# A change to a kernel

A Trainium2 kernel in raw Bass. Each change is traced through the code before it is run; then its result is given, and at the end why.

## The inputs

The reference program's inputs, by name, type and shape:

~~~text
x: float32 [4, 256, 256]
fside_BxSxS_0: float32 [4, 256, 256]
cond_512: float32 [4, 64]
L0_cond_w: float32 [256]
L0_cond_u: float32 [256]
L0_ffn_w_router: float32 [256]
L0_ffn_wq: float32 [256, 2048]
L0_ffn_bq: float32 [2048]
L0_ffn_wk: float32 [256, 1024]
L0_ffn_bk: float32 [1024]
L0_ffn_wv: float32 [256, 1024]
L0_ffn_bv: float32 [1024]
L0_ffn_wo: float32 [2048, 256]
L0_ffn_w_gate: float32 [256, 1024]
L0_ffn_w_up: float32 [256, 1024]
L0_ffn_w_down: float32 [1024, 256]
L0_ffn_ln1_w: float32 [256]
L0_ffn_ln2_w: float32 [256]
L1_cond_w: float32 [256]
L1_cond_u: float32 [256]
L1_ffn_gate_w: float32 [256, 64]
L1_ffn_bias: float32 [64]
L1_ffn_w_gate: float32 [64, 256, 96]
L1_ffn_w_up: float32 [64, 256, 96]
L1_ffn_w_down: float32 [64, 96, 256]
L1_ffn_ws_gate: float32 [256, 96]
L1_ffn_ws_up: float32 [256, 96]
L1_ffn_ws_down: float32 [96, 256]
L2_cond_w: float32 [256]
L2_cond_u: float32 [256]
L2_ffn_gate_w: float32 [8, 256]
L2_ffn_w_up: float32 [704, 256]
L2_ffn_w_gate: float32 [704, 256]
L2_ffn_w_down: float32 [256, 704]
L2_ffn_up_A: float32 [8, 16, 256]
L2_ffn_up_B: float32 [8, 704, 16]
L2_ffn_gate_A: float32 [8, 16, 256]
L2_ffn_gate_B: float32 [8, 704, 16]
L2_ffn_down_A: float32 [8, 16, 704]
L2_ffn_down_B: float32 [8, 256, 16]
L3_cond_w: float32 [256]
L3_cond_u: float32 [256]
L3_ffn_w_gating: float32 [2, 256, 1024]
L3_ffn_w_linear: float32 [1024, 256]
~~~

## The kernel

This version passes the check below. Parts that the changes do not touch are left out, as marked.

~~~python
from contextlib import ExitStack
import numpy as np
import concourse.bass as bass
import concourse.mybir as mybir
F32, BF16, U32, I32, I16 = (mybir.dt.float32, mybir.dt.bfloat16, mybir.dt.uint32, mybir.dt.int32, mybir.dt.int16)
ALU = mybir.AluOpType
ACT = mybir.ActivationFunctionType
AX = mybir.AxisListType
P = 128
B, T, C = 4, 256, 256
N = B * T
CT = C // P
NT = N // P
TD = 64
LAYERS = 4
CHUNK = 512
NCH = N // CHUNK
TOP = T // 8
HD, NH, NKV = 128, 16, 8
QK = NH + NKV
F0 = 1024
F0T = F0 // P
PICKED = -3e38
NOWHERE = 3e38
E1, K1, F1, G1, KG1 = 64, 6, 96, 8, 4
CAP = 2 * (2 * 128 * K1 // E1)
SLOTS = E1 * CAP
ST = SLOTS // P
GE = 8
NG = E1 // GE
GS = GE * CAP
GT = GS // P
ROW = C + E1
XRING = 12
LOW = -1e30
E2, R2, H2 = 8, 16, 704
# ... lines 37 to 39 left out
F3T = F3 // P
E4_MIN = 2.0 ** -6
E4_NAN = 2.0 ** 119.15
K_ID, K_IOTA, K_DESC = 0, P, P + N
K_CAUS = K_DESC + N
K_TAB = K_CAUS + P
TABW = 192
K_JM = K_TAB + 2 * TABW
K_BB = K_JM + TOP
K_EM = K_BB + 1
K_W = K_EM + ST * E1
V_W, V_U, V_WR, V_LN1, V_LN2 = 0, 8, 16, 18, 20
V_N = 22
def build(nc, I, out):
    ctx = ExitStack()
    with ctx:
        def sb(name, shape, dt=F32):
            return ctx.enter_context(nc.sbuf_tensor(name, shape, dt))
        sems = {}
        def S(name):
            if name not in sems:
                sems[name] = ctx.enter_context(nc.semaphore(name))
            return sems[name]
        xT, kT, ekT, ekvT, cT = (sb(n, [P, CT, N]) for n in ("xT", "kT", "ekT", "ekvT", "cT"))
        ratio = [sb(f"ratio{i}", [P, CT, N]) for i in range(2)]
        wA, wB, wC, wD = (sb(n, [P, CT, N]) for n in ("wkv_a", "wkv_b", "wkv_c", "wkv_d"))
# ... lines 66 to 72 left out
        AC = 25780
        arena = sb("arena", [P, AC])
        bank = [ctx.enter_context(nc.psum_tensor(f"bank{i}", [P, CHUNK], F32)) for i in range(8)]
        scratch = nc.dram_tensor("token_rows", [N + 1, ROW], F32, kind="Internal").ap()
        slotd = nc.dram_tensor("slot_tokens", [E1, CAP], F32, kind="Internal").ap()
        ident = const[:, K_ID:K_ID + P]
# ... lines 79 to 85 left out
        def at(off, *dims, rows=P):
            n = int(np.prod(dims))
            assert off + n <= AC, (off, dims)
            v = arena[0:rows, off:off + n]
            if len(dims) == 2:
                v = v.rearrange("p (a b) -> p a b", b=dims[1])
            if len(dims) == 3:
                v = v.rearrange("p (a b c) -> p a b c", b=dims[1], c=dims[2])
            return v
# ... lines 95 to 117 left out
        GW = GE * (2 * CT * F1 + C)
# ... lines 119 to 129 left out
        PW = 3 * GT * C // 2
# ... lines 131 to 149 left out
        aup, aga = at(2816, CT, P), at(3072, CT, P)
# ... lines 151 to 153 left out
        o = 10240
        zu, zg = at(o, N), at(o + N, N); lbuf = [at(o + 512 * i, 512) for i in range(8)]; o += 4096
        mt2, cw2 = at(o - 2048, N, rows=2 + 2 * E2), at(o - 1024, N, rows=2)
        m1b, m2b, c1b, c2b = (at(o + N * i, N) for i in range(4)); o += 4 * N
        zu1, zud, zg1, zgd = (at(o + N * i, N) for i in range(4)); o += 4 * N
        lg2, v82, i82, i82f = (at(o + 64 * i, NT, E2) for i in range(4)); o += 256
        oh2 = at(o, NT, 2 + 2 * E2); o += NT * (2 + 2 * E2)
        spread2 = at(2 * GW, 2, P, rows=2 + 2 * E2)
        s2 = at(o, 16, rows=2); gw2 = at(o + 16, CT, E2); o += 32
        wl3 = at(o, F3T * C // 2).bitcast(BF16).rearrange("p (a b) -> p a b", b=C); o += F3T * C // 2
        assert o <= AC, o
        c8 = at(0, N).bitcast(BF16).rearrange("p (a b) -> p a b", a=CT)
        mg3 = at(1024, CT, N)
        tmp3 = at(3072, CT, N)
        o = 10240
        g3 = [at(o + 256 * i, 256).bitcast(BF16) for i in range(2)]; o += 512
        gg3 = [at(o + 256 * i, 256).bitcast(BF16) for i in range(2)]; o += 512
        u3 = [at(o + 256 * i, 256).bitcast(BF16) for i in range(2)]; o += 512
        a3 = at(o, 256).bitcast(BF16); e3 = at(o + 256, 256).bitcast(BF16); b3 = at(o + 512, 256).bitcast(BF16)
        n3 = at(o + 768, 256).bitcast(BF16); o += 1024
        q3 = [at(o + 256 * i, 256).bitcast(BF16) for i in range(3)]; o += 768
        y3 = [at(o + 256 * i, 256).bitcast(BF16) for i in range(2)]; o += 512
        r3 = [at(o + 512 * i, 512) for i in range(2)]; o += 1024
        block = ctx.enter_context(nc.Block())
        def l2bufs(it):
            return lbuf[0], lbuf[1], lbuf[3 + (it % 2)], lbuf[2], lbuf[5 + (it % 2)], lbuf[7]
# ... lines 180 to 201 left out
            def experts(g):
                if g >= 2:
                    sp.wait_ge(S("ffn1_done"), g - 1)
                r = ring[g % 2]
                e = slice(g * GE, (g + 1) * GE)
                sp.dma_start(r["g"], I["w_gate1"][:, e, :]).then_inc(S(f"ring{g % 2}_in"), 16)
                sp.dma_start(r["u"], I["w_up1"][:, e, :]).then_inc(S(f"ring{g % 2}_in"), 16)
                sp.dma_start(r["d"], I["w_down1"][:, e, :]).then_inc(S(f"ring{g % 2}_in"), 16)
# ... lines 210 to 245 left out
        def _(pool):
            steps = [0]
            def step(ins):
                steps[0] += 1
                ins.then_inc(S("pool_step"), 1)
                pool.wait_ge(S("pool_step"), steps[0])
            g = nc.gpsimd
            def wkv_num(l):
                pool.wait_ge(S("num_scans"), l + 1)
                step(g.tensor_tensor(wA[:], wA[:], wB[:], ALU.add))
                step(g.tensor_tensor(wA[:], wA[:], ekvT[:], ALU.subtract))
                pool.wait_ge(S("euk_ready"), l + 1)
                step(g.tensor_tensor(wB[:], wD[:], kT[:], ALU.mult))
                g.tensor_tensor(wA[:], wA[:], wB[:], ALU.add).then_inc(S("num_ready"), 1)
            wkv_num(0)
            wkv_num(1)
            pool.wait_ge(S("scatter0_done"), 4)
            pool.wait_ge(S("x1_ready"), 4)
            g.memset(zrow, 0.0).then_inc(S("zrow_ready"), 1)
            for j in range(2):
                pool.wait_ge(S("shg_ready"), j + 1)
                pool.wait_ge(S("shu_read"), j + 1)
                cc = slice(j * CHUNK, (j + 1) * CHUNK)
                g.tensor_tensor(shh[:, cc], shh[:, cc], shg[:, cc], ALU.mult).then_inc(S("shh_ready"), 1)
            pool.wait_ge(S("toki_ready"), 1)
            pool.wait_ge(S("rows_out"), 48)
            for t in range(ST):
                if t >= XRING:
                    pool.wait_ge(S("xgT_done"), (t - XRING) // GT + 1)
                    pool.wait_ge(S("wslot_ready"), 1)
                g.indirect_dma_start(xg[:, t % XRING, :], None, scratch[:, :],
                                     bass.IndirectOffsetOnAxis(ap=toki[:, t:t + 1].bitcast(U32), axis=0)
                                     ).then_inc(S(f"gather{t // GT % 4}"), 16)
            wkv_num(2)
            wkv_num(3)
            for it in range(NCH * H2T):
                ch, f = divmod(it, H2T)
                fw = H2W[f]
                su, t1, c1, t2, c2, mix = l2bufs(it)
                cc = slice(ch * CHUNK, (ch + 1) * CHUNK)
                pool.wait_ge(S("h2_ready"), 2 * it + 1)
                g.tensor_tensor(c1[0:fw], t1[0:fw], c1b[0:fw, cc], ALU.mult).then_inc(S("ch_ready"), 1)
                pool.wait_ge(S("h2_ready"), 2 * it + 2)
                g.tensor_tensor(c2[0:fw], t2[0:fw], c2b[0:fw, cc], ALU.mult).then_inc(S("ch_ready"), 1)
                pool.wait_ge(S("ch_ready"), 3 * it + 2)
                if it >= 1:
                    pool.wait_ge(S("down2_done"), it)
                g.tensor_tensor(mix[0:fw], c1[0:fw], c2[0:fw], ALU.add).then_inc(S("ch_ready"), 1)
        @block.scalar
        def _(act):
            steps = [0]
            def step(ins):
                steps[0] += 1
                ins.then_inc(S("act_step"), 1)
                act.wait_ge(S("act_step"), steps[0])
            s = nc.scalar
            def euk(l):
                act.wait_ge(S("euk_arg"), l + 1)
                s.activation(wD[:], wD[:], ACT.Exp).then_inc(S("euk_ready"), 1)
            def den_guess(l):
                act.wait_ge(S("den_ready"), l + 1)
                step(s.activation(ratio[l % 2][:], wC[:], ACT.Ln))
                s.activation(ratio[l % 2][:], ratio[l % 2][:], ACT.Exp, scale=-1.0).then_inc(S("guess_ready"), 1)
            def gate(l):
                for ct in range(CT):
                    if l == 0:
                        act.wait_ge(S("x_in"), 16)
                    else:
                        act.wait_ge(S(f"x{l}_ready"), 2 * ct + 2 if l < 3 else 4)
                    s.activation(cT[:, ct, :], xT[:, ct, :], ACT.Sigmoid).then_inc(S("sig_ready"), 1)
            act.wait_ge(S("vecs_in"), 16)
            step(s.activation(dw[:], vecs[:, V_W:V_W + 8], ACT.Exp))
            s.activation(dw[:], dw[:], ACT.Exp, scale=-1.0).then_inc(S("dw_ready"), 1)
            act.wait_ge(S("tsum_ready"), 1)
            s.activation(tf[:], tsum[:], ACT.Exp, scale=-1.0).then_inc(S("tfe_ready"), 1)
            act.wait_ge(S("kc_ready"), 1)
            s.activation(ekT[:], wA[:], ACT.Exp).then_inc(S("ek_ready"), 1)
            euk(0)
            gate(0)
# ... lines 325 to 369 left out
            for g in range(NG):
                for ct in range(CT):
                    act.wait_ge(S("xgT_done"), g + 1)
                    if g >= 2:
                        act.wait_ge(S("gu1_done"), g - 1)
                    s.copy(xgT[g % 2][:, ct, :], bank[6 + ct][:, 0:GS]).then_inc(S("xgT_ready"), 1)
                act.wait_ge(S("gu1_done"), g + 1)
                if g >= 1:
                    act.wait_ge(S("h1_ready"), g)
                s.activation(sg1, bank[4][0:F1, 0:GS], ACT.Silu).then_inc(S("sg1_ready"), 1)
                if g in (2, 5):
                    euk(2 if g == 2 else 3)
                if g in (4, 7):
                    den_guess(2 if g == 4 else 3)
                for ct in range(CT):
                    act.wait_ge(S("ffn1_done"), g + 1)
                    if g >= 1:
                        act.wait_ge(S("outtr_done"), g)
                    s.copy(outT1[:, ct, :], bank[6 + ct][:, 0:GS]).then_inc(S("outT_ready"), 1)
            gate(2)
            act.wait_ge(S("shift2"), 1)
            s.activation(cw2, cw2, ACT.Exp).then_inc(S("exp2"), 1)
            for it in range(NCH * H2T):
                fw = H2W[it % H2T]
                su, t1, c1, t2, c2, mix = l2bufs(it)
                bu = bank[2 * (it % 2)]
                for k in range(2):
                    act.wait_ge(S(("first2_done", "second2_done")[k]), it + 1)
                    if 2 * it + k >= 1:
                        act.wait_ge(S("h2_ready"), 2 * it + k)
                    s.activation(su[0:fw], bu[0:fw, :], ACT.Silu).then_inc(S("silu2"), 1)
            gate(3)
            for it in range(NCH * F3T):
                act.wait_ge(S("gu3_done"), it + 1)
                if it >= 2:
                    act.wait_ge(S("prod3"), it - 1)
                step(s.copy(g3[it % 2], bank[2 * (it % 2)][:]))
                s.copy(u3[it % 2], bank[2 * (it % 2) + 1][:]).then_inc(S("u3_ready"), 1)
                s.activation(gg3[it % 2], g3[it % 2], ACT.Gelu_apprx_tanh).then_inc(S("gelu3"), 1)
                if it % F3T == F3T - 1:
                    for ct in range(CT):
# ... lines 411 to 415 left out
        def _(dve):
            steps = [0]
            def step(ins):
                steps[0] += 1
                ins.then_inc(S("dve_step"), 1)
                dve.wait_ge(S("dve_step"), steps[0])
            v = nc.vector
            def den_scans(l):
                for ct in range(CT):
                    for b in range(B):
                        d = dec[:, 2 * l + ct, b:b + 1].to_broadcast([P, T])
                        x = ekT[:, ct, b * T:(b + 1) * T]
                        v.tensor_tensor_scan(wC[:, ct, b * T:(b + 1) * T], d, x, 0.0, ALU.mult, ALU.add)
                        last = v.tensor_tensor_scan(back(wD, ct, b), d, back(ekT, ct, b), 0.0, ALU.mult, ALU.add)
                step(last)
                step(v.tensor_tensor(wC[:], wC[:], wD[:], ALU.add))
                for ct in range(CT):
                    last = v.tensor_scalar(wD[:, ct, :], kT[:, ct, :], vecs[:, V_U + 2 * l + ct:V_U + 2 * l + ct + 1], 30.0,
                                           ALU.add, ALU.min)
                last.then_inc(S("euk_arg"), 1)
            def back(buf, ct, b):
                return buf[:, ct, b * T:(b + 1) * T][:, ::-1]
            def num_scans(l):
                for ct in range(CT):
                    for b in range(B):
                        d = dec[:, 2 * l + ct, b:b + 1].to_broadcast([P, T])
                        v.tensor_tensor_scan(wA[:, ct, b * T:(b + 1) * T], d, ekvT[:, ct, b * T:(b + 1) * T], 0.0, ALU.mult, ALU.add)
                        last = v.tensor_tensor_scan(back(wB, ct, b), d, back(ekvT, ct, b), 0.0, ALU.mult, ALU.add)
                last.then_inc(S("num_scans"), 1)
            def den(l):
                step(v.tensor_tensor(wC[:], wC[:], ekT[:], ALU.subtract))
                dve.wait_ge(S("euk_ready"), l + 1)
                step(v.tensor_tensor(wC[:], wC[:], wD[:], ALU.add))
                v.tensor_scalar(wC[:], wC[:], 1e-8, None, ALU.max).then_inc(S("den_ready"), 1)
            def newton(l):
                y = ratio[l % 2][:]
                dve.wait_ge(S("guess_ready"), l + 1)
                step(v.tensor_tensor(wC[:], wC[:], y, ALU.mult))
                step(v.scalar_tensor_tensor(wC[:], wC[:], -2.0, y, ALU.add, ALU.mult))
            def quotient(l):
                dve.wait_ge(S("num_ready"), l + 1)
                for b in range(B):
                    last = v.scalar_tensor_tensor(ratio[l % 2][:, :, b * T:(b + 1) * T], wA[:, :, b * T:(b + 1) * T],
                                                  nosc[:, b:b + 1], wC[:, :, b * T:(b + 1) * T], ALU.mult, ALU.mult)
                last.then_inc(S("ratio_ready"), 1)
                dve.wait_ge(S("ratio_ready"), l + 1)
            def cond(l):
                for ct in range(CT):
                    dve.wait_ge(S("sig_ready"), 2 * l + ct + 1)
                    v.tensor_tensor(cT[:, ct, :], cT[:, ct, :], ratio[l % 2][:, ct, :], ALU.mult).then_inc(S("c_ready"), 1)
# ... lines 466 to 511 left out
            def sumsq(x, c):
                step(v.tensor_tensor(sq, x, x, ALU.mult))
                step(v.reduce_sum(col0[:, c:c + 1], sq, AX.X))
                v.tensor_scalar(col0[:, c:c + 1], col0[:, c:c + 1], 1.0 / C, 1e-6, ALU.mult, ALU.add).then_inc(S("ssq0"), 1)
# ... lines 516 to 644 left out
            def slot_weights(h):
                for t in range(4):
                    dve.wait_ge(S(f"gather{t}"), 16 * GT * (h + 1))
                if h == 0:
                    dve.wait_ge(S("shdown_done"), 1)
                step(v.tensor_tensor(wsel, xg[:, :, C:ROW], emask[:, h * XRING:(h + 1) * XRING, :], ALU.mult))
                v.reduce_sum(wslot[:, h * XRING:(h + 1) * XRING], wsel, AX.X).then_inc(S("wslot_ready"), 1)
                dve.wait_ge(S("wslot_ready"), h + 1)
            slot_weights(0)
            for g in range(NG):
# ... lines 655 to 660 left out
                if g >= 2:
                    dve.wait_ge(S("scat1_done"), (g - 1) * GT)
                for t in range(GT):
                    i = g * GT + t
                    v.tensor_scalar(st1[g % 2][:, t, :], iota, tokf[:, i:i + 1], None, ALU.is_equal).then_inc(S("st1_ready"), 1)
                dve.wait_ge(S("outtr_done"), g + 1)
                for t0, t1_, bk in ((0, 2, 4), (2, 3, 5)):
                    n = t1_ - t0
                    i = g * GT + t0
                    v.tensor_tensor(outw[:, t0:t1_, :], bank[bk][:, 0:n * C].rearrange("p (a c) -> p a c", a=n),
                                    wslot[:, i:i + n].unsqueeze(2).to_broadcast([P, n, C]), ALU.mult).then_inc(S("out1_ready"), 1)
                dve.wait_ge(S("out1_ready"), 2 * g + 2)
                for s_ in range(2):
                    step(v.tensor_copy(part1[g % 2][:, s_, :, :], outw))
                    step(v.tensor_tensor(outw, outw, part1[g % 2][:, s_, :, :], ALU.subtract))
                v.tensor_copy(part1[g % 2][:, 2, :, :], outw).then_inc(S("part1_ready"), 1)
                dve.wait_ge(S("part1_ready"), g + 1)
                if g == 1:
                    den_scans(2)
                if g == 2:
                    num_scans(2)
                if g == 3:
                    den(2)
                if g == 4:
                    newton(2)
                    quotient(2)
                    den_scans(3)
                if g == 5:
                    num_scans(3)
                if g == 6:
                    den(3)
            for i in range(4):
                ct, ch = divmod(i, 2)
                if i == 0:
                    dve.wait_ge(S("scat1_done"), ST)
                xx = xT[:, ct, ch * CHUNK:(ch + 1) * CHUNK]
                v.tensor_tensor(xx, xx, bank[i][:], ALU.add).then_inc(S("x2_ready"), 1)
            cond(2)
            dve.wait_ge(S("logit2_done"), 1)
# ... lines 700 to 717 left out
                                     ident[0:2 + 2 * E2, 2 + k * E2:2 + (k + 1) * E2].unsqueeze(2).to_broadcast([2 + 2 * E2, E2, R2]))
            last.then_inc(S("mt2_ready"), 1)
            dve.wait_ge(S("mt2_ready"), 1)
            vt = mt2[0:2, :].rearrange("p (b t) -> p b t", b=B)
            ct2 = cw2.rearrange("p (b t) -> p b t", b=B)
            step(v.reduce_max(s2[:, 0:B], vt, AX.X))
            v.tensor_tensor(ct2, vt, s2[:, 0:B].unsqueeze(2).to_broadcast([2, B, T]), ALU.subtract).then_inc(S("shift2"), 1)
            for i in range(4):
                k, j = divmod(i, 2)
                dve.wait_ge(S("mb2_done"), i + 1)
                last = v.tensor_scalar((m1b, m2b)[k][:, j * CHUNK:(j + 1) * CHUNK], bank[i][:], 2.0, None, ALU.mult)
                last.then_inc(S("mb2_ready"), 1)
            dve.wait_ge(S("exp2"), 1)
            step(v.reduce_sum(s2[:, B:2 * B], ct2, AX.X))
            step(v.reciprocal(s2[:, B:2 * B], s2[:, B:2 * B]))
            v.tensor_tensor(ct2, ct2, s2[:, B:2 * B].unsqueeze(2).to_broadcast([2, B, T]), ALU.mult).then_inc(S("cw2_ready"), 1)
            for i in range(4):
                z, j = divmod(i, 2)
                dve.wait_ge(S("z2_done"), i + 1)
                last = v.tensor_copy((zu, zg)[z][:, j * CHUNK:(j + 1) * CHUNK], bank[4 + i][:])
                last.then_inc(S("z2_read"), 1)
            dve.wait_ge(S("z2_read"), 4)
            v.tensor_tensor(zu1, zu, m1b, ALU.mult)
            v.tensor_tensor(zg1, zg, m1b, ALU.mult)
            v.tensor_tensor(zud, zu, m2b, ALU.mult)
            step(v.tensor_tensor(zgd, zg, m2b, ALU.mult))
            v.tensor_tensor(zud, zud, zu1, ALU.subtract)
            v.tensor_tensor(zgd, zgd, zg1, ALU.subtract).then_inc(S("zm_ready"), 1)
            for i in range(4):
                k, j = divmod(i, 2)
                dve.wait_ge(S("cb2_done"), i + 1)
                last = v.tensor_copy((c1b, c2b)[k][:, j * CHUNK:(j + 1) * CHUNK], bank[i][:])
                last.then_inc(S("cb2_ready"), 1)
            newton(3)
            quotient(3)
            def round_weights(i, part):
                raw, dst = ((wA, wg3[:, 0, :]), (wB, wg3[:, 1, :]), (wC, wl3))[i]
                raw, grid = raw[:].rearrange("p a b -> p (a b)"), wD[:].rearrange("p a b -> p (a b)")
                if part == 0:
                    dve.wait_ge(S("w3_in"), 48)
                    step(v.tensor_scalar(grid.bitcast(I32), raw.bitcast(I32), 0x7F800000, None, ALU.bitwise_and))
                    step(v.tensor_scalar(grid, grid, E4_MIN, 1.5 * 2.0 ** 20, ALU.max, ALU.mult))
                if part == 1:
                    step(v.tensor_tensor(raw, raw, grid, ALU.add))
                    step(v.tensor_tensor(raw, raw, grid, ALU.subtract))
                if part == 2:
                    step(v.tensor_scalar(grid, raw, E4_NAN, 0.0, ALU.mult, ALU.mult))
                    if len(dst.shape) == 3:
                        dst = dst.rearrange("p a b -> p (a b)")
                    step(v.tensor_tensor(dst, raw, grid, ALU.add))
            for it in range(NCH * H2T):
# ... lines 769 to 779 left out
                    round_weights(*divmod(it, 3))
                if it == 9:
                    v.engine_nop().then_inc(S("w3_ready"), 1)
                if f == H2T - 1:
                    dve.wait_ge(S("down2_done"), it + 1)
                    d1, d2 = zu1[:, cc], zud[:, cc]
                    v.tensor_tensor(d1, bank[6][:], m1b[:, cc], ALU.mult)
                    step(v.tensor_tensor(d2, bank[7][:], m2b[:, cc], ALU.mult))
                    v.tensor_tensor(d1, d1, d2, ALU.add).then_inc(S("dm2_ready"), 1)
                    for ct in range(CT):
                        dve.wait_ge(S("y2_done"), ch + 1)
                        xx = xT[:, ct, cc]
                        v.tensor_tensor(xx, xx, bank[4 + ct][:], ALU.add).then_inc(S("x3_ready"), 1)
            cond(3)
            dve.wait_ge(S("c_ready"), 8)
            step(v.tensor_scalar(mg3.bitcast(I32), cT[:].bitcast(I32), 0x7F800000, None, ALU.bitwise_and))
            step(v.tensor_scalar(mg3, mg3, E4_MIN, 1.5 * 2.0 ** 20, ALU.max, ALU.mult))
            step(v.tensor_tensor(tmp3, cT[:], mg3, ALU.add))
            step(v.tensor_tensor(tmp3, tmp3, mg3, ALU.subtract))
            step(v.tensor_scalar(mg3, tmp3, E4_NAN, 0.0, ALU.mult, ALU.mult))
            v.tensor_tensor(c8, tmp3, mg3, ALU.add).then_inc(S("c8_ready"), 1)
            for it in range(NCH * F3T):
                dve.wait_ge(S("u3_ready"), it + 1)
                dve.wait_ge(S("gelu3"), it + 1)
                v.tensor_tensor(a3, gg3[it % 2], u3[it % 2], ALU.mult).then_inc(S("prod3"), 1)
                dve.wait_ge(S("prod3"), it + 1)
                step(v.tensor_scalar(e3.bitcast(I16), a3.bitcast(I16), 0x7F80, None, ALU.bitwise_and))
                step(v.tensor_scalar(e3, e3, E4_MIN, 24.0, ALU.max, ALU.mult))
                step(v.tensor_tensor(b3, a3, e3, ALU.add))
                step(v.tensor_tensor(b3, b3, e3, ALU.subtract))
                step(v.tensor_scalar(n3, b3, E4_NAN, 0.0, ALU.mult, ALU.mult))
                if it >= 3:
                    dve.wait_ge(S("down3_done"), it - 2)
                v.tensor_tensor(q3[it % 3], b3, n3, ALU.add).then_inc(S("q3_ready"), 1)
                if it % F3T == F3T - 1:
                    ch = it // F3T
# ... lines 816 to 821 left out
        def _(pe):
            mm, tr = nc.tensor.matmul, nc.tensor.transpose
            def tokens_to_rows(banks, layer):
                for i in range(NT):
                    bk = bank[banks[i // 2]]
                    for ct in range(CT):
                        o_ = (i % 2) * C + ct * P
                        last = tr(bk[:, o_:o_ + P], cT[:, ct, i * P:(i + 1) * P], ident)
                    if i % 2:
                        last.then_inc(S(f"ctr{layer}_done"), 1)
# ... lines 832 to 854 left out
            def rows_to_channels(n):
                pe.wait_ge(S("xn_ready"), n + 1)
                for ct in range(CT):
                    last = tr(bank[6][:, ct * P:(ct + 1) * P], xn[:, ct * P:(ct + 1) * P], ident)
                last.then_inc(S("xnT_done"), 1)
# ... lines 860 to 953 left out
            def rows_in(g):
                pe.wait_ge(S(f"gather{g % 4}"), 16 * GT * (g // 4 + 1))
                if g == 0:
                    pe.wait_ge(S("v48_ready"), 1)
                else:
                    pe.wait_ge(S("outT_ready"), 2 * g)
                for t in range(GT):
                    i = g * GT + t
                    for ct in range(CT):
                        last = tr(bank[6 + ct][:, t * P:(t + 1) * P], xg[:, i % XRING, ct * P:(ct + 1) * P], ident)
                last.then_inc(S("xgT_done"), 1)
# ... lines 965 to 979 left out
            def down(g):
                r = ring[g % 2]
                pe.wait_ge(S("h1_ready"), g + 1)
                for e in range(GE):
                    for ct in range(CT):
                        last = mm(bank[6 + ct][:, e * CAP:(e + 1) * CAP], r["d"][:, e, ct * P:(ct + 1) * P],
                                  h1[:, e * CAP:(e + 1) * CAP], start=True, stop=True)
                last.then_inc(S("ffn1_done"), 1)
            def rows_out(g):
                pe.wait_ge(S("outT_ready"), 2 * g + 2)
                for t in range(GT):
                    for ct in range(CT):
                        last = tr(bank[4 + t // 2][:, (t % 2) * C + ct * P:(t % 2) * C + (ct + 1) * P],
                                  outT1[:, ct, t * P:(t + 1) * P], ident)
                last.then_inc(S("outtr_done"), 1)
            def scatter(g, t):
                i = g * GT + t
                pe.wait_ge(S("st1_ready"), i + 1)
                pe.wait_ge(S("part1_ready"), g + 1)
                for ct in range(CT):
                    for s_ in range(3):
                        for ch in range(NCH):
                            last = mm(bank[2 * ct + ch][:], part1[g % 2][:, s_, t, ct * P:(ct + 1) * P],
                                      st1[g % 2][:, t, ch * CHUNK:(ch + 1) * CHUNK], start=False, stop=(i == ST - 1 and s_ == 2))
                last.then_inc(S("scat1_done"), 1)
# ... lines 1005 to 1016 left out
            for t in range(GT):
                scatter(NG - 1, t)
            pe.wait_ge(S("c_ready"), 6)
            pe.wait_ge(S("gw2_in"), 16)
            for i in range(NT):
                for ct in range(CT):
                    last = mm(bank[4][:, i * E2:(i + 1) * E2], cT[:, ct, i * P:(i + 1) * P], gw2[:, ct, :],
                              start=(ct == 0), stop=(ct == CT - 1))
            last.then_inc(S("logit2_done"), 1)
            pe.wait_ge(S("oh2_ready"), 1)
            W2 = 2 + 2 * E2
            for i in range(NT):
                last = tr(bank[5 + i // 4][0:W2, (i % 4) * P:(i % 4 + 1) * P], oh2[:, i, :], ident)
                if i % 4 == 3:
                    last.then_inc(S("ohT2_done"), 1)
            pe.wait_ge(S("mt2_ready"), 1)
            pe.wait_ge(S("x2_ready"), 4)
            for i in range(4):
                k, j = divmod(i, 2)
                mm(bank[i][:], spread2[:, k, :],
                   mt2[:, j * CHUNK:(j + 1) * CHUNK], start=True, stop=True).then_inc(S("mb2_done"), 1)
            pe.wait_ge(S("w2a_in"), 96)
            for i in range(4):
                z, j = divmod(i, 2)
                for ct in range(CT):
                    last = mm(bank[4 + i][:], (aup, aga)[z][:, ct, :], cT[:, ct, j * CHUNK:(j + 1) * CHUNK],
                              start=(ct == 0), stop=(ct == CT - 1))
                last.then_inc(S("z2_done"), 1)
            pe.wait_ge(S("cw2_ready"), 1)
            for i in range(4):
                k, j = divmod(i, 2)
                pe.wait_ge(S("mb2_ready"), i + 1)
                mm(bank[i][:], ident[0:2, k:k + 1].to_broadcast([2, P]), cw2[:, j * CHUNK:(j + 1) * CHUNK],
                   start=True, stop=True).then_inc(S("cb2_done"), 1)
            pe.wait_ge(S("zm_ready"), 1)
            pe.wait_ge(S("w2b_in"), 80)
            pe.wait_ge(S("cb2_ready"), 4)
            def gu2(it, k):
                ch, f = divmod(it, H2T)
                fw = H2W[f]
                cc = slice(ch * CHUNK, (ch + 1) * CHUNK)
                fs = slice(f * P, f * P + fw)
                bu, bg = bank[2 * (it % 2)], bank[2 * (it % 2) + 1]
                if k:
                    pe.wait_ge(S("h2_ready"), 2 * it + 1)
                elif it >= 2:
                    pe.wait_ge(S("h2_ready"), 2 * (it - 1))
                for bk, w, lb, z in ((bu, wup2, bup, (zu1, zud)[k]), (bg, wga2, bga, (zg1, zgd)[k])):
                    if k == 0:
                        for ct in range(CT):
                            mm(bk[0:fw, :], w[:, ct, fs], cT[:, ct, cc], start=(ct == 0), stop=False, skip_group_check=True)
                    last = mm(bk[0:fw, :], lb[:, fs], z[:, cc], start=False, stop=True, skip_group_check=True)
                last.then_inc(S(("first2_done", "second2_done")[k]), 1)
            def down2(it):
                ch, f = divmod(it, H2T)
                fw = H2W[f]
                su, t1, c1, t2, c2, mix = l2bufs(it)
                if f == 0 and ch:
                    pe.wait_ge(S("dm2_ready"), ch)
                    pe.wait_ge(S("x3_ready"), 2 * ch)
                pe.wait_ge(S("ch_ready"), 3 * it + 2)
                for k, cc_ in ((0, c1), (1, c2)):
                    mm(bank[6 + k][:], adn[0:fw, f, :], cc_[0:fw], start=(f == 0), stop=(f == H2T - 1))
                pe.wait_ge(S("ch_ready"), 3 * it + 3)
                for ct in range(CT):
                    last = mm(bank[4 + ct][:], wdn2[0:fw, f, ct * P:(ct + 1) * P], mix[0:fw], start=(f == 0), stop=False)
                last.then_inc(S("down2_done"), 1)
            NI = NCH * H2T
            gu2(0, 0)
            for it in range(NI):
                if it + 1 < NI:
                    gu2(it + 1, 0)
                gu2(it, 1)
# ... lines 1090 to 1096 left out
                        last = mm(bank[4 + ct][:], bdn[:, ct * P:(ct + 1) * P], zu1[:, ch * CHUNK:(ch + 1) * CHUNK],
                                  start=False, stop=True)
                    last.then_inc(S("y2_done"), 1)
            pe.wait_ge(S("c8_ready"), 1)
            pe.wait_ge(S("w3_ready"), 1)
            def gu3(it):
                ch, f = divmod(it, F3T)
                cc = slice(ch * CHUNK, (ch + 1) * CHUNK)
                if it >= 2:
                    pe.wait_ge(S("u3_ready"), it - 1)
                    pe.wait_ge(S("gelu3"), it - 1)
                for bk, o_ in ((bank[2 * (it % 2)], 0), (bank[2 * (it % 2) + 1], F3)):
                    for ct in range(CT):
                        last = mm(bk[:], wg3[:, ct, o_ + f * P:o_ + (f + 1) * P], c8[:, ct, cc], start=(ct == 0), stop=(ct == CT - 1))
                last.then_inc(S("gu3_done"), 1)
# ... lines 1112 to 1136 left out
def kernel(**inp):
# ... lines 1138 to 1140 left out
    def halves(w):
        return np.ascontiguousarray(w.reshape(-1, P, w.shape[1]).transpose(1, 0, 2))
    def cols(v):
        return v.reshape(CT, P).T
# ... lines 1145 to 1175 left out
    for name, x in arr.items():
        maps["in_" + name] = np.ascontiguousarray(x)
        aps[name] = nc.dram_tensor("in_" + name, list(x.shape), mybir.dt.from_np(x.dtype), kind="ExternalInput").ap()
    out = nc.dram_tensor("out_x", [P, CT, N], F32, kind="ExternalOutput").ap()
# ... lines 1180 to 1184 left out
~~~

## The check

Each version is built for the chip and then run in the instruction-level simulator with its race detector on. The run must end, and the outputs must be finite and agree with the reference within bounds. A version can fail by a data race, a semaphore race, a deadlock, NaN or inf, wrong values, a read of memory that it has not written, or a refusal by the build. The simulator fills memory that was never written with NaN and refuses most reads of bytes that still belong to an earlier tile. The race detector takes semaphore waits and drains, with what follows from them, as order. Queue order serves between TensorE's matmuls and transposes, except in the row-tile case below; on another engine it does not order a compute instruction's write after an earlier compute instruction's read, whatever the distance. It also counts as data races, when nothing orders them, two engines on one PSUM bank and 32-partition quadrant, reads included; two matmuls from different row tiles of one tiling mode into one bank and quadrant; and two Pool instructions in which different Q7 cores both read or both write the same 16 partitions, the cores being counted from each operand's start partition. A wait on an engine's compute instruction covers its earlier compute instructions. Most reads of SBUF or PSUM bytes last written under another tensor's name are refused, padding included.

## Change 1, to the kernel above

~~~diff
--- before.py
+++ after.py
@@ -154,22 +154,21 @@
         o = 10240
         zu, zg = at(o, N), at(o + N, N); lbuf = [at(o + 512 * i, 512) for i in range(8)]; o += 4096
         mt2, cw2 = at(o - 2048, N, rows=2 + 2 * E2), at(o - 1024, N, rows=2)
+        spread2 = at(o + 2 * N, 2, P, rows=2 + 2 * E2)
         m1b, m2b, c1b, c2b = (at(o + N * i, N) for i in range(4)); o += 4 * N
         zu1, zud, zg1, zgd = (at(o + N * i, N) for i in range(4)); o += 4 * N
         lg2, v82, i82, i82f = (at(o + 64 * i, NT, E2) for i in range(4)); o += 256
         oh2 = at(o, NT, 2 + 2 * E2); o += NT * (2 + 2 * E2)
-        spread2 = at(2 * GW, 2, P, rows=2 + 2 * E2)
         s2 = at(o, 16, rows=2); gw2 = at(o + 16, CT, E2); o += 32
         wl3 = at(o, F3T * C // 2).bitcast(BF16).rearrange("p (a b) -> p a b", b=C); o += F3T * C // 2
         assert o <= AC, o
-        c8 = at(0, N).bitcast(BF16).rearrange("p (a b) -> p a b", a=CT)
-        mg3 = at(1024, CT, N)
-        tmp3 = at(3072, CT, N)
+        c8 = wA[:, 0, :].bitcast(BF16).rearrange("p (a b) -> p a b", a=CT)
+        mg3, tmp3 = wB, wD
         o = 10240
         g3 = [at(o + 256 * i, 256).bitcast(BF16) for i in range(2)]; o += 512
         gg3 = [at(o + 256 * i, 256).bitcast(BF16) for i in range(2)]; o += 512
         u3 = [at(o + 256 * i, 256).bitcast(BF16) for i in range(2)]; o += 512
-        a3 = at(o, 256).bitcast(BF16); e3 = at(o + 256, 256).bitcast(BF16); b3 = at(o + 512, 256).bitcast(BF16)
+        a3 = [at(o + 4096 + 256 * i, 256).bitcast(BF16) for i in range(2)]; e3 = at(o + 256, 256).bitcast(BF16); b3 = at(o + 512, 256).bitcast(BF16)
         n3 = at(o + 768, 256).bitcast(BF16); o += 1024
         q3 = [at(o + 256 * i, 256).bitcast(BF16) for i in range(3)]; o += 768
         y3 = [at(o + 256 * i, 256).bitcast(BF16) for i in range(2)]; o += 512
@@ -276,8 +275,12 @@
                 g.indirect_dma_start(xg[:, t % XRING, :], None, scratch[:, :],
                                      bass.IndirectOffsetOnAxis(ap=toki[:, t:t + 1].bitcast(U32), axis=0)
                                      ).then_inc(S(f"gather{t // GT % 4}"), 16)
-            wkv_num(2)
+                if t == XRING + GT - 1:
+                    wkv_num(2)
             wkv_num(3)
+            pool.wait_ge(S("mb2_ready"), 4)
+            g.tensor_tensor(zud, m2b, m1b, ALU.subtract).then_inc(S("mdiff_ready"), 1)
+            pool.wait_ge(S("cb2_read"), 4)
             for it in range(NCH * H2T):
                 ch, f = divmod(it, H2T)
                 fw = H2W[f]
@@ -291,6 +294,23 @@
                 if it >= 1:
                     pool.wait_ge(S("down2_done"), it)
                 g.tensor_tensor(mix[0:fw], c1[0:fw], c2[0:fw], ALU.add).then_inc(S("ch_ready"), 1)
+            def round_input(ch):
+                cc = slice(ch * CHUNK, (ch + 1) * CHUNK)
+                m, t = mg3[:, :, cc], tmp3[:, :, cc]
+                pool.wait_ge(S("mg3_ready"), ch + 1)
+                step(g.tensor_tensor(t, cT[:, :, cc], m, ALU.add))
+                step(g.tensor_tensor(t, t, m, ALU.subtract))
+                step(g.tensor_scalar(m, t, E4_NAN, 0.0, ALU.mult, ALU.mult))
+                g.tensor_tensor(c8[:, :, cc], t, m, ALU.add).then_inc(S("c8_ready"), 1)
+            round_input(0)
+            for it in range(NCH * F3T):
+                pool.wait_ge(S("u3_ready"), it + 1)
+                pool.wait_ge(S("gelu3"), it + 1)
+                if it >= 2:
+                    pool.wait_ge(S("a3_read"), it - 1)
+                g.tensor_tensor(a3[it % 2], gg3[it % 2], u3[it % 2], ALU.mult).then_inc(S("prod3"), 1)
+                if it == 1:
+                    round_input(1)
         @block.scalar
         def _(act):
             steps = [0]
@@ -311,8 +331,12 @@
                     if l == 0:
                         act.wait_ge(S("x_in"), 16)
                     else:
-                        act.wait_ge(S(f"x{l}_ready"), 2 * ct + 2 if l < 3 else 4)
+                        act.wait_ge(S(f"x{l}_ready"), 2 * ct + 2)
                     s.activation(cT[:, ct, :], xT[:, ct, :], ACT.Sigmoid).then_inc(S("sig_ready"), 1)
+            def gate3(ch):
+                cc = slice(ch * CHUNK, (ch + 1) * CHUNK)
+                act.wait_ge(S("x3_ready"), 2 * ch + 2)
+                s.activation(cT[:, :, cc], xT[:, :, cc], ACT.Sigmoid).then_inc(S("sig3_ready"), 1)
             act.wait_ge(S("vecs_in"), 16)
             step(s.activation(dw[:], vecs[:, V_W:V_W + 8], ACT.Exp))
             s.activation(dw[:], dw[:], ACT.Exp, scale=-1.0).then_inc(S("dw_ready"), 1)
@@ -377,18 +401,26 @@
                 if g >= 1:
                     act.wait_ge(S("h1_ready"), g)
                 s.activation(sg1, bank[4][0:F1, 0:GS], ACT.Silu).then_inc(S("sg1_ready"), 1)
-                if g in (2, 5):
-                    euk(2 if g == 2 else 3)
-                if g in (4, 7):
-                    den_guess(2 if g == 4 else 3)
+                if g in (1, 6):
+                    euk(2 if g == 1 else 3)
+                if g in (3, 7):
+                    den_guess(2 if g == 3 else 3)
                 for ct in range(CT):
                     act.wait_ge(S("ffn1_done"), g + 1)
                     if g >= 1:
                         act.wait_ge(S("outtr_done"), g)
                     s.copy(outT1[:, ct, :], bank[6 + ct][:, 0:GS]).then_inc(S("outT_ready"), 1)
             gate(2)
+            for i in range(4):
+                z, j = divmod(i, 2)
+                act.wait_ge(S("z2_done"), i + 1)
+                s.copy((zu, zg)[z][:, j * CHUNK:(j + 1) * CHUNK], bank[i][:]).then_inc(S("z2_read"), 1)
             act.wait_ge(S("shift2"), 1)
             s.activation(cw2, cw2, ACT.Exp).then_inc(S("exp2"), 1)
+            for i in range(4):
+                k, j = divmod(i, 2)
+                act.wait_ge(S("cb2_done"), i + 1)
+                s.copy((c1b, c2b)[k][:, j * CHUNK:(j + 1) * CHUNK], bank[4 + i][:]).then_inc(S("cb2_read"), 1)
             for it in range(NCH * H2T):
                 fw = H2W[it % H2T]
                 su, t1, c1, t2, c2, mix = l2bufs(it)
@@ -398,7 +430,9 @@
                     if 2 * it + k >= 1:
                         act.wait_ge(S("h2_ready"), 2 * it + k)
                     s.activation(su[0:fw], bu[0:fw, :], ACT.Silu).then_inc(S("silu2"), 1)
-            gate(3)
+                if it == 9:
+                    gate3(0)
+            gate3(1)
             for it in range(NCH * F3T):
                 act.wait_ge(S("gu3_done"), it + 1)
                 if it >= 2:
@@ -663,6 +697,20 @@
                 for t in range(GT):
                     i = g * GT + t
                     v.tensor_scalar(st1[g % 2][:, t, :], iota, tokf[:, i:i + 1], None, ALU.is_equal).then_inc(S("st1_ready"), 1)
+                if g == 0:
+                    den_scans(2)
+                if g == 1:
+                    num_scans(2)
+                if g == 2:
+                    den(2)
+                if g == 4:
+                    newton(2)
+                    quotient(2)
+                if g == 5:
+                    den_scans(3)
+                if g == 6:
+                    num_scans(3)
+                    den(3)
                 dve.wait_ge(S("outtr_done"), g + 1)
                 for t0, t1_, bk in ((0, 2, 4), (2, 3, 5)):
                     n = t1_ - t0
@@ -675,20 +723,8 @@
                     step(v.tensor_tensor(outw, outw, part1[g % 2][:, s_, :, :], ALU.subtract))
                 v.tensor_copy(part1[g % 2][:, 2, :, :], outw).then_inc(S("part1_ready"), 1)
                 dve.wait_ge(S("part1_ready"), g + 1)
-                if g == 1:
-                    den_scans(2)
-                if g == 2:
-                    num_scans(2)
-                if g == 3:
-                    den(2)
-                if g == 4:
-                    newton(2)
-                    quotient(2)
-                    den_scans(3)
-                if g == 5:
-                    num_scans(3)
-                if g == 6:
-                    den(3)
+            newton(3)
+            quotient(3)
             for i in range(4):
                 ct, ch = divmod(i, 2)
                 if i == 0:
@@ -718,38 +754,34 @@
                                      ident[0:2 + 2 * E2, 2 + k * E2:2 + (k + 1) * E2].unsqueeze(2).to_broadcast([2 + 2 * E2, E2, R2]))
             last.then_inc(S("mt2_ready"), 1)
             dve.wait_ge(S("mt2_ready"), 1)
+            def masks(k):
+                for j in range(2):
+                    dve.wait_ge(S("mb2_done"), 2 * k + j + 1)
+                    v.tensor_scalar((m1b, m2b)[k][:, j * CHUNK:(j + 1) * CHUNK], bank[4 + 2 * k + j][:], 2.0, None,
+                                    ALU.mult).then_inc(S("mb2_ready"), 1)
+                dve.wait_ge(S("mb2_ready"), 2 * k + 2)
             vt = mt2[0:2, :].rearrange("p (b t) -> p b t", b=B)
             ct2 = cw2.rearrange("p (b t) -> p b t", b=B)
+            masks(0)
+            dve.wait_ge(S("z2_read"), 4)
+            v.tensor_tensor(zu1, zu, m1b, ALU.mult).then_inc(S("zm_ready"), 1)
+            v.tensor_tensor(zg1, zg, m1b, ALU.mult).then_inc(S("zm_ready"), 1)
+            masks(1)
             step(v.reduce_max(s2[:, 0:B], vt, AX.X))
             v.tensor_tensor(ct2, vt, s2[:, 0:B].unsqueeze(2).to_broadcast([2, B, T]), ALU.subtract).then_inc(S("shift2"), 1)
-            for i in range(4):
-                k, j = divmod(i, 2)
-                dve.wait_ge(S("mb2_done"), i + 1)
-                last = v.tensor_scalar((m1b, m2b)[k][:, j * CHUNK:(j + 1) * CHUNK], bank[i][:], 2.0, None, ALU.mult)
-                last.then_inc(S("mb2_ready"), 1)
+            dve.wait_ge(S("mdiff_ready"), 1)
+            v.tensor_tensor(zgd, zg, zud, ALU.mult).then_inc(S("zm_ready"), 1)
+            v.tensor_tensor(zud, zu, zud, ALU.mult).then_inc(S("zm_ready"), 1)
             dve.wait_ge(S("exp2"), 1)
             step(v.reduce_sum(s2[:, B:2 * B], ct2, AX.X))
             step(v.reciprocal(s2[:, B:2 * B], s2[:, B:2 * B]))
             v.tensor_tensor(ct2, ct2, s2[:, B:2 * B].unsqueeze(2).to_broadcast([2, B, T]), ALU.mult).then_inc(S("cw2_ready"), 1)
-            for i in range(4):
-                z, j = divmod(i, 2)
-                dve.wait_ge(S("z2_done"), i + 1)
-                last = v.tensor_copy((zu, zg)[z][:, j * CHUNK:(j + 1) * CHUNK], bank[4 + i][:])
-                last.then_inc(S("z2_read"), 1)
-            dve.wait_ge(S("z2_read"), 4)
-            v.tensor_tensor(zu1, zu, m1b, ALU.mult)
-            v.tensor_tensor(zg1, zg, m1b, ALU.mult)
-            v.tensor_tensor(zud, zu, m2b, ALU.mult)
-            step(v.tensor_tensor(zgd, zg, m2b, ALU.mult))
-            v.tensor_tensor(zud, zud, zu1, ALU.subtract)
-            v.tensor_tensor(zgd, zgd, zg1, ALU.subtract).then_inc(S("zm_ready"), 1)
-            for i in range(4):
-                k, j = divmod(i, 2)
-                dve.wait_ge(S("cb2_done"), i + 1)
-                last = v.tensor_copy((c1b, c2b)[k][:, j * CHUNK:(j + 1) * CHUNK], bank[i][:])
-                last.then_inc(S("cb2_ready"), 1)
-            newton(3)
-            quotient(3)
+            def cond3(ch):
+                cc = slice(ch * CHUNK, (ch + 1) * CHUNK)
+                dve.wait_ge(S("sig3_ready"), ch + 1)
+                step(v.tensor_tensor(cT[:, :, cc], cT[:, :, cc], ratio[3 % 2][:, :, cc], ALU.mult))
+                step(v.tensor_scalar(mg3[:, :, cc].bitcast(I32), cT[:, :, cc].bitcast(I32), 0x7F800000, None, ALU.bitwise_and))
+                v.tensor_scalar(mg3[:, :, cc], mg3[:, :, cc], E4_MIN, 1.5 * 2.0 ** 20, ALU.max, ALU.mult).then_inc(S("mg3_ready"), 1)
             def round_weights(i, part):
                 raw, dst = ((wA, wg3[:, 0, :]), (wB, wg3[:, 1, :]), (wC, wl3))[i]
                 raw, grid = raw[:].rearrange("p a b -> p (a b)"), wD[:].rearrange("p a b -> p (a b)")
@@ -780,6 +812,8 @@
                     round_weights(*divmod(it, 3))
                 if it == 9:
                     v.engine_nop().then_inc(S("w3_ready"), 1)
+                if it == 10:
+                    cond3(0)
                 if f == H2T - 1:
                     dve.wait_ge(S("down2_done"), it + 1)
                     d1, d2 = zu1[:, cc], zud[:, cc]
@@ -790,22 +824,14 @@
                         dve.wait_ge(S("y2_done"), ch + 1)
                         xx = xT[:, ct, cc]
                         v.tensor_tensor(xx, xx, bank[4 + ct][:], ALU.add).then_inc(S("x3_ready"), 1)
-            cond(3)
-            dve.wait_ge(S("c_ready"), 8)
-            step(v.tensor_scalar(mg3.bitcast(I32), cT[:].bitcast(I32), 0x7F800000, None, ALU.bitwise_and))
-            step(v.tensor_scalar(mg3, mg3, E4_MIN, 1.5 * 2.0 ** 20, ALU.max, ALU.mult))
-            step(v.tensor_tensor(tmp3, cT[:], mg3, ALU.add))
-            step(v.tensor_tensor(tmp3, tmp3, mg3, ALU.subtract))
-            step(v.tensor_scalar(mg3, tmp3, E4_NAN, 0.0, ALU.mult, ALU.mult))
-            v.tensor_tensor(c8, tmp3, mg3, ALU.add).then_inc(S("c8_ready"), 1)
+            cond3(1)
             for it in range(NCH * F3T):
-                dve.wait_ge(S("u3_ready"), it + 1)
-                dve.wait_ge(S("gelu3"), it + 1)
-                v.tensor_tensor(a3, gg3[it % 2], u3[it % 2], ALU.mult).then_inc(S("prod3"), 1)
                 dve.wait_ge(S("prod3"), it + 1)
-                step(v.tensor_scalar(e3.bitcast(I16), a3.bitcast(I16), 0x7F80, None, ALU.bitwise_and))
+                a = a3[it % 2]
+                step(v.tensor_scalar(e3.bitcast(I16), a.bitcast(I16), 0x7F80, None, ALU.bitwise_and))
                 step(v.tensor_scalar(e3, e3, E4_MIN, 24.0, ALU.max, ALU.mult))
-                step(v.tensor_tensor(b3, a3, e3, ALU.add))
+                v.tensor_tensor(b3, a, e3, ALU.add).then_inc(S("a3_read"), 1)
+                dve.wait_ge(S("a3_read"), it + 1)
                 step(v.tensor_tensor(b3, b3, e3, ALU.subtract))
                 step(v.tensor_scalar(n3, b3, E4_NAN, 0.0, ALU.mult, ALU.mult))
                 if it >= 3:
@@ -1023,6 +1049,14 @@
                     last = mm(bank[4][:, i * E2:(i + 1) * E2], cT[:, ct, i * P:(i + 1) * P], gw2[:, ct, :],
                               start=(ct == 0), stop=(ct == CT - 1))
             last.then_inc(S("logit2_done"), 1)
+            pe.wait_ge(S("x2_ready"), 4)
+            pe.wait_ge(S("w2a_in"), 96)
+            for i in range(4):
+                z, j = divmod(i, 2)
+                for ct in range(CT):
+                    last = mm(bank[i][:], (aup, aga)[z][:, ct, :], cT[:, ct, j * CHUNK:(j + 1) * CHUNK],
+                              start=(ct == 0), stop=(ct == CT - 1))
+                last.then_inc(S("z2_done"), 1)
             pe.wait_ge(S("oh2_ready"), 1)
             W2 = 2 + 2 * E2
             for i in range(NT):
@@ -1030,27 +1064,17 @@
                 if i % 4 == 3:
                     last.then_inc(S("ohT2_done"), 1)
             pe.wait_ge(S("mt2_ready"), 1)
-            pe.wait_ge(S("x2_ready"), 4)
             for i in range(4):
                 k, j = divmod(i, 2)
-                mm(bank[i][:], spread2[:, k, :],
+                mm(bank[4 + i][:], spread2[:, k, :],
                    mt2[:, j * CHUNK:(j + 1) * CHUNK], start=True, stop=True).then_inc(S("mb2_done"), 1)
-            pe.wait_ge(S("w2a_in"), 96)
-            for i in range(4):
-                z, j = divmod(i, 2)
-                for ct in range(CT):
-                    last = mm(bank[4 + i][:], (aup, aga)[z][:, ct, :], cT[:, ct, j * CHUNK:(j + 1) * CHUNK],
-                              start=(ct == 0), stop=(ct == CT - 1))
-                last.then_inc(S("z2_done"), 1)
-            pe.wait_ge(S("cw2_ready"), 1)
-            for i in range(4):
-                k, j = divmod(i, 2)
-                pe.wait_ge(S("mb2_ready"), i + 1)
-                mm(bank[i][:], ident[0:2, k:k + 1].to_broadcast([2, P]), cw2[:, j * CHUNK:(j + 1) * CHUNK],
-                   start=True, stop=True).then_inc(S("cb2_done"), 1)
-            pe.wait_ge(S("zm_ready"), 1)
-            pe.wait_ge(S("w2b_in"), 80)
-            pe.wait_ge(S("cb2_ready"), 4)
+            def weights_to_rows():
+                pe.wait_ge(S("cw2_ready"), 1)
+                for i in range(4):
+                    k, j = divmod(i, 2)
+                    pe.wait_ge(S("mb2_ready"), i + 1)
+                    mm(bank[4 + i][:], ident[0:2, k:k + 1].to_broadcast([2, P]), cw2[:, j * CHUNK:(j + 1) * CHUNK],
+                       start=True, stop=True).then_inc(S("cb2_done"), 1)
             def gu2(it, k):
                 ch, f = divmod(it, H2T)
                 fw = H2W[f]
@@ -1061,16 +1085,23 @@
                     pe.wait_ge(S("h2_ready"), 2 * it + 1)
                 elif it >= 2:
                     pe.wait_ge(S("h2_ready"), 2 * (it - 1))
+                else:
+                    pe.wait_ge(S("z2_read"), 4)
                 for bk, w, lb, z in ((bu, wup2, bup, (zu1, zud)[k]), (bg, wga2, bga, (zg1, zgd)[k])):
                     if k == 0:
                         for ct in range(CT):
                             mm(bk[0:fw, :], w[:, ct, fs], cT[:, ct, cc], start=(ct == 0), stop=False, skip_group_check=True)
+                    if it == 0:
+                        pe.wait_ge(S("zm_ready"), 2 * k + 2)
                     last = mm(bk[0:fw, :], lb[:, fs], z[:, cc], start=False, stop=True, skip_group_check=True)
                 last.then_inc(S(("first2_done", "second2_done")[k]), 1)
             def down2(it):
                 ch, f = divmod(it, H2T)
                 fw = H2W[f]
                 su, t1, c1, t2, c2, mix = l2bufs(it)
+                if it == 0:
+                    pe.wait_ge(S("w2b_in"), 80)
+                    pe.wait_ge(S("cb2_read"), 4)
                 if f == 0 and ch:
                     pe.wait_ge(S("dm2_ready"), ch)
                     pe.wait_ge(S("x3_ready"), 2 * ch)
@@ -1083,6 +1114,7 @@
                 last.then_inc(S("down2_done"), 1)
             NI = NCH * H2T
             gu2(0, 0)
+            weights_to_rows()
             for it in range(NI):
                 if it + 1 < NI:
                     gu2(it + 1, 0)
@@ -1097,11 +1129,11 @@
                         last = mm(bank[4 + ct][:], bdn[:, ct * P:(ct + 1) * P], zu1[:, ch * CHUNK:(ch + 1) * CHUNK],
                                   start=False, stop=True)
                     last.then_inc(S("y2_done"), 1)
-            pe.wait_ge(S("c8_ready"), 1)
             pe.wait_ge(S("w3_ready"), 1)
             def gu3(it):
                 ch, f = divmod(it, F3T)
                 cc = slice(ch * CHUNK, (ch + 1) * CHUNK)
+                pe.wait_ge(S("c8_ready"), ch + 1)
                 if it >= 2:
                     pe.wait_ge(S("u3_ready"), it - 1)
                     pe.wait_ge(S("gelu3"), it - 1)
~~~

### Trace

1. The hunks in order.
 - `spread2` moves from `2 * GW` to `o + 2 * N`. `c8`, `mg3`, `tmp3` move into `wA`, `wB`, `wD`. `a3` becomes two buffers.
 - Pool: `wkv_num(2)` moves to t == 14. New on Pool: the mask difference into `zud` (`mdiff_ready`), a `cb2_read` wait, `round_input`, and the layer 3 product.
 - ACT: `gate(3)` becomes `gate3(ch)` with `sig3_ready`. `euk` and `den_guess` move. ACT takes the z2 copies from banks 0-3 and the cb2 copies from banks 4-7.
 - DVE: the layer 2 and 3 scans move within the g loop. `masks`, `zm_ready` counted per instruction, `cond3`, and `a3_read` are new.
 - PE: the z2 matmuls move ahead into banks 0-3, mb2 and cb2 go to banks 4-7, the `zm_ready` waits split, and `w2b_in` moves to `down2(0)`. `c8_ready` is awaited per chunk.

2. Arena addresses. GW = 8*(2*2*96 + 256) = 5120, so the old `spread2` stood at 10240, where `zu` begins. ACT now fills `zu` early, hence the move to 14336 + 2048 = 16384, which is `c1b`. Does ACT overwrite `spread2` before PE reads it? The `c1b` copy waits `cb2_done`, and PE issues cb2 after the mb2 matmuls that read `spread2`. A wait on a PE instruction covers its earlier ones, so this closes.

3. `a3` lies at 11776 + 4096 = 15872 to 16384, the second half of `m2b` (15360 to 16384). The last `m2b` read is DVE's `d2` at it = 11. Pool's first write waits `u3_ready` 1. ACT signals that after `gate3(1)`, which waits `x3_ready` 4, after the `d2` step. Ordered. The two slots are reused at it >= 2 under `a3_read >= it - 1`, and DVE gives that count on the last reader of iteration it - 2.

4. `wkv_num(2)` on Pool: GT = 3 and ST = 24, so XRING + GT - 1 = 14. Can it deadlock the gathers? It waits `num_scans` 3 (DVE at g = 1) and `euk_ready` 3 (ACT at g = 1, fed by `den_scans(2)` at DVE g = 0). By then groups 0 to 4 are gathered, and the printed work up to g = 1 names no later gather. The `slot_weights(1)` call is left out. The later gathers wait only on `xgT_done`.

5. The scans. ACT `den_guess(2)` at g = 3 needs `den_ready` 3 from DVE g = 2. `quotient(2)` at g = 4 waits `num_ready` 3 and then `ratio_ready` 3, so `den_scans(3)` at g = 5 may rewrite `wC` and `wD`. At g = 6, `num_scans(3)` may rewrite `wA` for the same reason, and `den(3)` waits `euk_ready` 4 from ACT g = 6, whose `euk_arg` 4 came at g = 5. After the loop `newton(3)` waits `guess_ready` 4 from ACT g = 7. No cycle is visible here.

6. PSUM in the layer 2 setup. z2 writes banks 0-3 after `x2_ready` 4, when DVE has read them. mb2 writes banks 4-7 after `mt2_ready`, with the logits and one-hots already consumed. cb2 reuses bank 4 + i after `mb2_ready` i + 1. `gu2(0,0)` and `gu2(1,0)` wait `z2_read` 4, and `down2(0)` waits `cb2_read` 4. All are ordered by bank. The loads behind `w2a_in` and `w2b_in` are left out, so their split is not judged.

7. The early start of layer 2: `gu2(0,0)` needs only `zm_ready` 2, yet ACT's `su` is `lbuf[0]`, the first half of `zu`. Can silu overwrite `zu` while DVE still needs it for `zud`? ACT first passes four `cb2_done` waits. PE gives those after `cw2_ready`, whose DVE instruction follows both products, with `step` waits between. Closed. Pool's `c1`, `c2` and `mix` wait `cb2_read` 4 and inherit the same order.

8. The four `zm_ready` instructions one by one. `zu1` and `zg1` write separate buffers. Then `dve.wait_ge(S("mdiff_ready"), 1)` orders Pool's write of the mask difference into `zud`. Next come
 `v.tensor_tensor(zgd, zg, zud, ALU.mult).then_inc(S("zm_ready"), 1)`
 `v.tensor_tensor(zud, zu, zud, ALU.mult).then_inc(S("zm_ready"), 1)`.
 The first reads `zud` (1024 floats at 19456) and raises `zm_ready` to 3. The second writes those same 1024 floats and raises it to 4. Does anything make the second wait for the first? The next DVE wait after them is `exp2`, which comes later. `zm_ready` is awaited by PE alone, as `2 * k + 2`. No `step` and no drain stands between them.

9. Could queue order serve? The check states that off TensorE it does not order a write after an earlier read, whatever the distance. The Trainium skill on VectorE describes a pipeline flush after each op as a start-to-start gap and not a data-visibility fence, so it is no substitute for a wait. The second instruction reading and writing its own `zud` in place is one instruction and harmless. The pair is the unordered one. The removed code had `step(v.tensor_tensor(zgd, zg, m2b, ALU.mult))` before it rewrote `zud`, and that wait went with the block.

10. The remaining places. `cond3(0)` at it = 10 writes `wB`, whose weight rounding ended with steps at it = 5. Pool writes `wD` and `wA` only after `mg3_ready`, later than the rounding at it = 8. `gate3(0)` rewrites `cT` chunk 0 after `x3_ready` 2, which follows `y2_done` 1 and so PE's reads of that chunk. `c8` as `wA[:, 0, :]` has 1024 floats, giving [P, 2, 1024] in bf16. Both operands of the Pool rounding are in SBUF, which that engine may access.

11. `c8_ready` 1 releases `gu3(0)` while DVE may still be in its final adds. `gu3` writes banks 0 to 3, and Pool has by then passed `h2_ready` 24, given after the h2 products. Those adds use banks 4 to 7, so there is no clash. Pool's `round_input(1)` waits `mg3_ready` 2, given before DVE's layer 3 loop, so it does not wait on a later product.

12. Weighing: the deadlock and bank questions close on printed waits. What stays open is the DVE write of `zud` after the read by the `zgd` product, on every schedule, with no semaphore between them. The arithmetic would be right if the pair ran strictly in order, so wrong values are the weaker forecast. The race detector should report a data race on `zud` during the layer 2 setup, before layer 3 begins.

Verdict before the run: it fails with a data race (chance of passing: 7 in 100).

### Result

The version passed the check.

## Why change 1 passed

A near version failed with a data race:

~~~text
RaceCondition: Single-core race (core 0)
WRITE(arena) without proper synchronization with prior op WRITE(arena) which is Activation instruction #103, but this WRITE is only synchronized with Activation instructions through #102.
Prior Instruction I-692 : ACT TensorCopy wait:S[z2_done]>=1 out=[dt.float32@arena_set+10240:[[25780, 128], [1, 512]]] in=[dt.float32@bank0_set:[[512, 128], [1, 512]]]  update:S[z2_read]++1
Current Instruction I-1665 : DVE TensorCopy out=[dt.float32@arena_set+10240:[[25780, 18], [1, 128]]] in=[dt.float32@const_set+2:[[4257, 18], [1, 8], [0, 16]]] 
~~~

From that version to this one:

~~~diff
--- before.py
+++ after.py
@@ -155,9 +155,9 @@
         zu, zg = at(o, N), at(o + N, N); lbuf = [at(o + 512 * i, 512) for i in range(8)]; o += 4096
         mt2, cw2 = at(o - 2048, N, rows=2 + 2 * E2), at(o - 1024, N, rows=2)
+        spread2 = at(o + 2 * N, 2, P, rows=2 + 2 * E2)
         m1b, m2b, c1b, c2b = (at(o + N * i, N) for i in range(4)); o += 4 * N
         zu1, zud, zg1, zgd = (at(o + N * i, N) for i in range(4)); o += 4 * N
         lg2, v82, i82, i82f = (at(o + 64 * i, NT, E2) for i in range(4)); o += 256
         oh2 = at(o, NT, 2 + 2 * E2); o += NT * (2 + 2 * E2)
-        spread2 = at(2 * GW, 2, P, rows=2 + 2 * E2)
         s2 = at(o, 16, rows=2); gw2 = at(o + 16, CT, E2); o += 32
         wl3 = at(o, F3T * C // 2).bitcast(BF16).rearrange("p (a b) -> p a b", b=C); o += F3T * C // 2
~~~

The place most easily broken is the arena overlap once z2 runs early. ACT now fills `zu` at 10240 while DVE may still be building `spread2`. `spread2 = at(o + 2 * N, 2, P, rows=2 + 2 * E2)` puts that table at 14336 + 2048 = 16384, on `c1b`. ACT rewrites `c1b` only after `cb2_done`, which PE gives behind its mb2 reads of `spread2`, and those follow `mt2_ready`.

In the near version `spread2` stayed at `2 * GW`. The message names ACT's copy from bank0 to 10240 (I-692) and a DVE copy of 128 elements on 18 partitions to 10240 (I-1665). These are the `zu` copy and the `spread2` fill at k = 0, by their addresses, bank and source slice, and DVE was ordered only with Activation instructions through #102. The rule that decides is the message's: two engines' writes to the same bytes need an order.

The `zud` pair that the trace blamed did not stop the run. No printed line puts a wait between the `zgd` product and the `zud` product, and the stated check does not take queue order there. Why the detector stayed silent is not shown; that the in-place write's own read of `zud` stands as the latest read is only a guess. The Trainium skill calls VectorE's queue strict FIFO. The pair was not run on a chip.

The trace in hindsight. Step 9 went wrong; the facts in step 8 hold. "The pair is the unordered one" was taken as an almost certain report, on the general rule about a write after an earlier read. The second product, `v.tensor_tensor(zud, zu, zud, ALU.mult)`, also reads `zud`, and step 9 dismissed this as harmless without asking whether it changes what the detector compares. Printed code shows that in-place form, but not the detector's bookkeeping, so that confidence was unfounded.

Step 9 also leaned on the skill's warning about the flush. That warning concerns a read after a write, with stale data, and this pair is a write after a read. Step 12 made of this the forecast that the detector "should report a data race on `zud`"; the passing run refutes that forecast, though still no printed wait stands between the two. Step 4's "The later gathers wait only on `xgT_done`" is also inexact: the loop waits `wslot_ready` 1 as well, which is already met by then. The removed `step` it cited made the writes of `zu1`, `zg1`, `zud` and `zgd` complete before the subtractions read them, so it guarded a different set of accesses.

Step 2 did reach the risk that the near version shows: it computed 10240 and 16384 correctly and closed the rewrite of `c1b`.

To carry over. When copies move earlier and to another engine, recompute the address of every buffer aliased with their destination and find the wait that orders its writers. Do not carry a warning about a read after a write over to a write after a read on one VectorE queue; for that pair the check's own rule is the argument, and one passing in-place pair does not lift it.
